# A change to a kernel

A Trainium2 kernel in Tile. Each change is traced through the code before it is run; then its result is given, and at the end why.

## The inputs

From the reference program:

~~~python
kernel_name = 'mk_xattn_seq_d1_seqx_r4_c0a098'
~~~

The reference program's inputs, by name, type and shape:

~~~text
x: float32 [2, 1024, 256]
ctx_768: float32 [2, 154, 192]
L0_xattn_ln1_g: float32 [256]
L0_xattn_ln1_b: float32 [256]
L0_xattn_ln2_g: float32 [256]
L0_xattn_ln2_b: float32 [256]
L0_xattn_ln3_g: float32 [256]
L0_xattn_ln3_b: float32 [256]
L0_xattn_sa_wq: float32 [256, 1024]
L0_xattn_sa_wk: float32 [256, 1024]
L0_xattn_sa_wv: float32 [256, 1024]
L0_xattn_sa_wo: float32 [1024, 256]
L0_xattn_sa_bo: float32 [256]
L0_xattn_ca_wq: float32 [256, 1024]
L0_xattn_ca_wk: float32 [192, 1024]
L0_xattn_ca_wv: float32 [192, 1024]
L0_xattn_ca_wo: float32 [1024, 256]
L0_xattn_ca_bo: float32 [256]
L0_xattn_ff_w1: float32 [256, 2048]
L0_xattn_ff_b1: float32 [2048]
L0_xattn_ff_w2: float32 [1024, 256]
L0_xattn_ff_b2: float32 [256]
~~~

## The kernel

This version passes the check below.

~~~python
from contextlib import ExitStack
import concourse.bass as bass
import concourse.tile as tile
from concourse import mybir
from concourse.masks import make_identity
from concourse._compat import with_exitstack
F32 = mybir.dt.float32
AF = mybir.ActivationFunctionType
ALU = mybir.AluOpType
AX = mybir.AxisListType
P = 128
EPS = 1e-5
@with_exitstack
def tile_transformer_block(ctx: ExitStack, tc: tile.TileContext, a: dict, out: bass.AP):
    nc = tc.nc
    x, cond = a["x"], a["ctx_768"]
    w = {k[len("L0_xattn_"):]: v for k, v in a.items() if k.startswith("L0_xattn_")}
    B, S, D = x.shape
    T, DC = cond.shape[1:]
    DA = w["sa_wq"].shape[1]
    DF = w["ff_w2"].shape[0]
    DH = 64
    NPAIR = DA // (2 * DH)
    HP = NPAIR // 2
    NT = S // P
    GT = 4
    NG = NT // GT
    NC = D // P
    HR = P // 2
    NH = D // HR
    CC = DC // 2
    KP = T // 2
    KB = 32
    NB = -(-T // KB)
    VC = 2 * P
    HB = 512
    QG = 2 * KB
    TP = NB * KB
    NM = P // QG
    QH = S // 2
    GH = QH // QG
    NK = HB // KB
    TG = HB // T
    NF = DF // P
    SH = GH // 2
    TF = 2
    LAG = SH // 2
    scale = DH ** -0.5
    const = ctx.enter_context(tc.tile_pool(name="const", bufs=1))
    one = ctx.enter_context(tc.tile_pool(name="one", bufs=1))
    wpool = ctx.enter_context(tc.tile_pool(name="w", bufs=1))
    p2 = ctx.enter_context(tc.tile_pool(name="p2", bufs=2))
    small = ctx.enter_context(tc.tile_pool(name="small", bufs=4))
    pt_ = ctx.enter_context(tc.tile_pool(name="pt", bufs=2))
    pp_ = ctx.enter_context(tc.tile_pool(name="pp", bufs=6))
    ps_s = ctx.enter_context(tc.tile_pool(name="ps_s", bufs=2, space=bass.MemoryType.PSUM))
    ps_m = ctx.enter_context(tc.tile_pool(name="ps_m", bufs=2, space=bass.MemoryType.PSUM))
    ps_o = ctx.enter_context(tc.tile_pool(name="ps_o", bufs=2, space=bass.MemoryType.PSUM))
    def mm_tile(name):
        return ps_m.tile([P, HB], F32, tag="mm", name=name)
    def sum_tile(name):
        return ps_o.tile([P, HB], F32, tag="po", name=name)
    xt = {
        (b, g): const.tile([P, GT, D], F32, tag=f"x{b}{g}", name=f"x{b}{g}")
        for b in range(B) for g in range(NG)
    }
    def load_x(queue, b, t):
        queue.dma_start(
            out=xt[b, t // GT][:, t % GT:t % GT + 2, :],
            in_=x[b, t * P:(t + 2) * P, :].rearrange("(t p) d -> p t d", p=P),
        )
    names = ["ln1_g", "ln1_b", "ln2_g", "ln2_b", "ln3_g", "ln3_b", "ff_b1"]
    twice = names[:4]
    n_of = {n: w[n].shape[0] // (HR if n in twice else P) for n in names}
    n_rows = sum(n_of.values())
    cols = const.tile([P, n_rows], F32, tag="cols", name="cols")
    row_of, r = {}, 0
    for n in names:
        k = n_of[n]
        row_of[n] = r
        if n.startswith("ln1"):
            n_cols = r + k
        r += k
    rows = pp_.tile([n_rows - n_cols, P], F32, tag="P", name="rows")
    for t in range(0, NT // 2, 2):
        load_x(nc.sync, 0, t)
        load_x(nc.scalar, 0, NT // 2 + t)
    for n in names[:2]:
        for r0 in range(0, P, HR):
            (nc.scalar if n == names[0] else nc.sync).dma_start(
                out=cols[r0:r0 + HR, row_of[n]:row_of[n] + NH],
                in_=w[n].rearrange("(r p) -> p r", p=HR),
            )
    bias = {}
    def load_bias(n):
        bias[n] = one.tile([P, D], F32, tag="bias", name=n)
        nc.sync.dma_start(out=bias[n], in_=w[n].partition_broadcast(P))
    def load_rows(pool, tag, name, src, p, queue=nc.sync):
        c = src.shape[0] // p
        t = pool.tile([p, c, src.shape[1]], F32, tag=tag, name=name)
        queue.dma_start(out=t, in_=src.rearrange("(c p) f -> p c f", p=p))
        return t
    def load_slice(name, c0, n, p):
        own = w[name][:, c0:c0 + n]
        if p != HR:
            return load_rows(wpool, name[3:], f"{name}_{c0}", own, p)
        t = wpool.tile(
            [P, NH, n], F32, tag=name[3:], name=f"{name}_{c0}", bufs=2 if name[3:] == "wq" else 1)
        for r0 in range(0, P, HR):
            nc.sync.dma_start(out=t[r0:r0 + HR], in_=own.rearrange("(c p) f -> p c f", p=HR))
        return t
    wsl, wo = {}, {}
    def load_weights(kind, pr, what):
        if kind == "sa" or what == "q" or what == "k":
            wsl[kind, pr, what] = load_slice(
                f"{kind}_w{what}", pr * P, P, HR if kind == "sa" or what == "q" else CC)
        elif pr % 2 == 0:
            wsl[kind, pr, what] = load_slice(f"{kind}_w{what}", pr * P, VC, CC)
    def load_out(kind):
        wo[kind] = load_rows(const, "wo", kind + "_wo", w[kind + "_wo"], P)
    def load_ahead_parts():
        wo["sa"] = const.tile([P, NPAIR, D], F32, tag="wo", name="sa_wo")
        def tile_of_x(t):
            nc.sync.dma_start(
                out=xt[B - 1, t // GT][:, t % GT, :], in_=x[B - 1, t * P:(t + 1) * P, :])
        def chunk(i):
            nc.sync.dma_start(out=wo["sa"][:, i, :], in_=w["sa_wo"][i * P:(i + 1) * P, :])
        pieces = ([lambda t=t: tile_of_x(t) for t in tile_order("sa")]
                  + [lambda i=i: chunk(i) for i in range(NPAIR)])
        slots = [u * 2 * SH + n for u in range(1, HP + 1) for n in (0, 1, 4, 5)]
        return dict(zip(slots, pieces))
    for what in "qkv":
        load_weights("sa", 0, what)
    for n in names[2:]:
        own = rows[row_of[n] - n_cols:row_of[n] - n_cols + n_of[n], :]
        p = HR if n in twice else P
        for f in range(0, P, p):
            nc.sync.dma_start(out=own[:, f:f + p], in_=w[n].rearrange("(r p) -> r p", p=p))
    cn = []
    for b in range(B):
        cn.append(pp_.tile([KP, 2, DC], F32, tag="P", name=f"cn{b}"))
        nc.sync.dma_start(out=cn[b], in_=cond[b].rearrange("(t p) d -> p t d", p=KP))
    load_bias("sa_bo")
    power = const.tile([P, 2], F32, tag="power", name="power")
    nc.gpsimd.memset(power, -0.5)
    ident = const.tile([P, P], F32, tag="ident", name="ident")
    make_identity(nc, ident)
    ctxT = const.tile([CC, 2, B * TP], F32, tag="ctxT", name="ctxT")
    nc.gpsimd.memset(ctxT, 0.0)
    def turn_rows():
        pt = spare["bank"]("p_rows")
        nc.tensor.transpose(
            pt[:, :n_rows - n_cols], rows, ident[:n_rows - n_cols, :n_rows - n_cols]
        )
        return lambda: nc.scalar.copy(cols[:, n_cols:], pt[:, :n_rows - n_cols])
    def turn_context(b):
        pc = spare["bank"](f"pc{b}")
        for c in range(2):
            for i in range(2):
                nc.tensor.transpose(
                    pc[:CC, c * T + i * KP:c * T + (i + 1) * KP],
                    cn[b][:, i, c * CC:(c + 1) * CC], ident[:KP, :KP],
                )
        return lambda: nc.scalar.copy(
            ctxT[:, :, b * TP:b * TP + T], pc[:CC, :2 * T].rearrange("p (c k) -> p c k", c=2)
        )
    hT, vs, qk, oT = {}, {}, {}, {}
    spare = {"bank": mm_tile, "out": mm_tile}
    added = set()
    def norm_pieces(kind, b, first=False):
        ln = {"sa": "ln1", "ca": "ln2", "ff": "ln3"}[kind]
        g0, b0 = row_of[ln + "_g"], row_of[ln + "_b"]
        st = {}
        nh = NC if kind == "ff" else NH
        order = tile_order(kind)
        def stats(t):
            if t == 0:
                st["hT"] = hT[kind, b] = p2.tile(
                    [P, nh, NC * S // nh], F32, tag="hT", name=f"hT_{ln}_{b}")
            if t % 2 == 0:
                st["mv", t] = small.tile([P, 2, 2], F32, tag="mv", name=f"mv_{ln}_{b}_{t}")
            s6 = small.tile([P, 6], F32, tag="st", name=f"st_{ln}_{b}_{t}")
            nc.vector.bn_stats(s6, xt[b, order[t] // GT][:, order[t] % GT, :])
            nc.vector.bn_aggr(st["mv", t // 2 * 2][:, t % 2, :], s6)
        def deviation(t):
            mv = st["mv", t]
            var = small.tile([P, 2], F32, tag="var", name=f"var_{ln}_{b}_{t}")
            (nc.vector if first else nc.gpsimd).tensor_scalar(
                var, mv[:, :, 1], EPS, 1.0, op0=ALU.add, op1=ALU.mult
            )
            rstd = small.tile([P, 2], F32, tag="rstd", name=f"rstd_{ln}_{b}_{t}")
            nc.gpsimd.tensor_tensor(rstd, var, power, ALU.pow)
            st["rstd", t] = rstd
        def normalize(t):
            rstd = st["rstd", t]
            off = small.tile([P, 2], F32, tag="off", name=f"off_{ln}_{b}_{t}")
            nc.vector.scalar_tensor_tensor(
                off, st["mv", t][:, :, 0], -1.0, rstd, op0=ALU.mult, op1=ALU.mult
            )
            pool, tag = (one, "xn") if narrow(kind, b) and not first else (pp_, "P")
            xn = pool.tile([P, nh, 2, D // nh], F32, tag=tag, name=f"xn_{ln}_{b}_{t}")
            st["xn", t] = xn
            for i in range(2):
                xs = xt[b, order[t + i] // GT][:, order[t + i] % GT, :]
                xs, own = xs.rearrange("p (c d) -> p c d", c=nh), xn[:, :, i, :]
                if kind == "ca" and not narrow(kind, b) or first and i == 1:
                    nc.gpsimd.tensor_scalar(
                        own, xs, rstd[:, i:i + 1], off[:, i:i + 1], op0=ALU.mult, op1=ALU.add)
                else:
                    nc.scalar.activation(
                        own, xs, AF.Identity, bias=off[:, i:i + 1], scale=rstd[:, i:i + 1])
        def turn(t):
            n = 2 if first else 1
            bank = mm_tile if first and t == 2 else spare["bank"]
            ph = [bank(f"ph_{ln}_{b}_{t}_{i}") for i in range(n)]
            for i in range(2 * D // P):
                nc.tensor.transpose(
                    ph[i * n * P // (2 * D)][:, i % (2 * D // P // n) * P:][:, :P],
                    st["xn", t].rearrange("p c i d -> p (c i d)")[:, i * P:(i + 1) * P], ident)
            def store():
                k = NC * 2 * P // nh
                for c in range(nh):
                    own = st["hT"][:, c, t // 2 * k:(t // 2 + 1) * k]
                    turned = ph[c * n // nh][:, c % (nh // n) * k:][:, :k]
                    gain, shift = cols[:, g0 + c:g0 + c + 1], cols[:, b0 + c:b0 + c + 1]
                    if first and c < nh // 2:
                        nc.vector.tensor_scalar(
                            own, turned, gain, shift, op0=ALU.mult, op1=ALU.add
                        )
                    else:
                        nc.scalar.activation(own, turned, AF.Identity, bias=shift, scale=gain)
            return store
        return (
            [lambda t=t: stats(t) for t in range(NT)],
            *([lambda t=t, f=f: f(t) for t in range(0, NT, 2)] for f in (deviation, normalize, turn)),
        )
    def tile_order(kind):
        if kind == "ff":
            return list(range(NT))
        return [t for i in range(NT // 2) for t in (i, NT // 2 + i)]
    def narrow(kind, b):
        return kind == "sa" or kind == "ca" and b < B - 1
    def add_biases(kind, b):
        bo = {"sa": "sa_bo", "ca": "ca_bo", "ff": "ff_b2"}[kind]
        def add(t):
            xs = xt[b, t // GT][:, t % GT, :]
            nc.gpsimd.tensor_tensor(xs, xs, bias[bo], ALU.add)
        later.extend(lambda t=t: add(t) for t in range(NT))
        if b == B - 1 and kind != "ff":
            later.append(lambda: load_bias({"sa": "ca_bo", "ca": "ff_b2"}[kind]))
    def norm_beside(kind, b):
        after = {"sa": None, "ca": "sa", "ff": "ca"}[kind]
        stats, deviation, normalize, turn = norm_pieces(kind, b)
        n = 1 if narrow(kind, b) else 2
        lag = {}
        for fns, first in ((turn, 3), (stats, 0), (deviation, 1), (normalize, 2)):
            for i, fn in enumerate(fns):
                t = i if fns is stats else 2 * i + 1
                lag.setdefault(first + t // n, []).append((fn, fns is turn))
        for k in range(NT // n + 3):
            tiles = tile_order(kind)[k * n:(k + 1) * n]
            needs = [(after, b, half, t) for half in range(2) for t in tiles if after]
            def step(fns=lag[k]):
                done = [fn() for fn, _ in fns]
                return next((fn for fn in done if fn), None)
            side.append((any(turns for _, turns in lag[k]), needs, step))
        if not narrow(kind, b):
            side.append((False, (), lambda: add_biases(kind, b)))
    def two_banks(name):
        return [mm_tile(f"{name}_{r}") for r in range(2)]
    def project_both(pq, wt, h, m, t0=0, n=S // 2, at=0):
        for c in range(NH):
            for f in range(0, P, m):
                for r in range(2):
                    own = slice(r * HR, (r + 1) * HR)
                    nc.tensor.matmul(
                        pq[r][f:f + m, at:at + n], lhsT=wt[own, c, f:f + m],
                        rhs=h[own, c, t0:t0 + n], start=(c == 0), stop=(c == NH - 1),
                        tile_position=(r * HR, f),
                    )
    def take_both(dst, pq, mul=None, t0=0, n=S // 2, shared=False):
        for r in range(2):
            k0, own = r * S // 2 + t0, pq[r][:, :n]
            if mul is not None:
                if shared and r:
                    nc.vector.tensor_scalar(
                        dst[:, k0:k0 + n], own, mul, 1.0, op0=ALU.mult, op1=ALU.mult)
                else:
                    nc.scalar.activation(dst[:, k0:k0 + n], own, AF.Copy, scale=mul)
                continue
            dk = dst.rearrange("p (h n j) -> p n h j", h=2, j=KB)[:, k0 // QG:(k0 + n) // QG]
            own = own.rearrange("p (n h j) -> p n h j", h=2, j=KB)
            if shared and r:
                nc.vector.tensor_copy(dk, own)
            else:
                nc.scalar.copy(dk, own)
    def project_self_values(v, pv, wt, h, i0, n, soon):
        for i in range(i0, i0 + n):
            for c in range(NH):
                for r in range(2):
                    own = slice(r * HR, (r + 1) * HR)
                    nc.tensor.matmul(
                        pv[r][:, i * P:(i + 1) * P], lhsT=h[own, c, i * P:(i + 1) * P],
                        rhs=wt[own, c, :], start=(c == 0), stop=(c == NH - 1),
                        tile_position=(r * HR, 0),
                    )
        def store():
            tiles = [slice(r * GT + i0, r * GT + i0 + n) for r in range(2)]
            for r in range(2):
                nc.scalar.copy(
                    v[:, tiles[r], 0, :],
                    pv[r][:, i0 * P:(i0 + n) * P].rearrange("p (t d) -> p t d", d=P))
            if i0 + n == GT:
                move()
        def other_half():
            nc.sync.dma_start(out=v[:QG, :, 1, :], in_=v[QG:, :, 0, :])
            nc.sync.dma_start(out=v[QG:, :, 1, :], in_=v[:QG, :, 0, :])
        def move():
            if soon:
                other_half()
            else:
                later.append(other_half)
        return store
    def costing(n, fn):
        fn.banks = n
        return fn
    def self_unit(b, pr):
        qk["sa", b, pr] = (
            p2.tile([P, S], F32, tag="QT", name=f"q_sa{b}_{pr}"),
            p2.tile([P, S], F32, tag="KT", name=f"k_sa{b}_{pr}"),
            pt_.tile([P, NT, 2, P], F32, tag="V", name=f"v_sa{b}_{pr}"),
        )
    def self_queries(b, pr, m=KB, t0=0):
        pq = two_banks(f"pq_sa{b}_{pr}")
        project_both(pq, wsl["sa", pr, "q"], hT["sa", b], m, t0, S // 2 - t0)
        return lambda: take_both(qk["sa", b, pr][0], pq, scale, t0, S // 2 - t0)
    def self_pieces(b, pr, parts=1):
        def q():
            self_unit(b, pr)
            return self_queries(b, pr)
        def k():
            pk = two_banks(f"pk_sa{b}_{pr}")
            project_both(pk, wsl["sa", pr, "k"], hT["sa", b], KB)
            return lambda: take_both(qk["sa", b, pr][1], pk)
        return [costing(2, q), costing(2, k)] + value_pieces(b, pr, parts)
    def value_pieces(b, pr, parts, soon=True):
        n = GT // parts
        return [
            costing(2, lambda i=i: project_self_values(
                qk["sa", b, pr][2], two_banks(f"pv_sa{b}_{pr}_{i}"), wsl["sa", pr, "v"],
                hT["sa", b], i * n, n, soon))
            for i in range(parts)
        ]
    def out_piece(kind, b, half, t):
        o = oT[kind, b, half]
        py = spare["out"](f"py_{kind}{b}_{half}_{t}")
        for i in range(HP):
            nc.tensor.matmul(
                py[:, :D], lhsT=o[:, i, t * P:(t + 1) * P], rhs=wo[kind][:, half * HP + i, :],
                start=(i == 0), stop=(i == HP - 1),
            )
        xs = xt[b, t // GT][:, t % GT, :]
        def add():
            nc.vector.tensor_tensor(xs, py[:, :D], xs, ALU.add)
            added.add((kind, b, half, t))
        add.adds = True
        return add
    def scores(u, q, k, g):
        sc = ps_s.tile([P, 2, HB], F32, tag="s", name=f"s_{u}")
        for a4 in range(4):
            a2, h = divmod(a4, 2)
            for j in range(2):
                r = slice(j * DH, (j + 1) * DH)
                c = g * QG + a2 * KB
                nc.tensor.matmul(
                    sc[a4 * KB:(a4 + 1) * KB, j, :], lhsT=q[r, c:c + KB],
                    rhs=k[r, h * HB:(h + 1) * HB], start=True, stop=True,
                    tile_position=(j * DH, a4 * KB),
                )
        return sc
    def exponents(u, sc, st, i):
        pr = pp_.tile([P, 2, HB], F32, tag="P", name=f"p_{u}")
        for j in range(2):
            nc.scalar.activation(
                pr[:, j, :], sc[:, j, :], AF.Exp, bias=st[:, 0, 0, i, j:j + 1],
                accum_out=st[:, 0, 1, i, j:j + 1],
            )
        return pr
    def exchange(st):
        for a4 in range(4):
            o4 = a4 ^ 1
            nc.sync.dma_start(
                out=st[a4 * KB:(a4 + 1) * KB, 1], in_=st[o4 * KB:(o4 + 1) * KB, 0]
            )
    def join(u, st):
        dd = small.tile([P, 2, 4], F32, tag="dd", name=f"dd_{u}")
        neg = st[:, :, 0].rearrange("p s i j -> p s (i j)")
        nc.gpsimd.tensor_tensor(dd[:, 0, :], neg[:, 1, :], neg[:, 0, :], ALU.subtract)
        nc.gpsimd.tensor_tensor(dd[:, 1, :], neg[:, 0, :], neg[:, 1, :], ALU.subtract)
        nc.gpsimd.tensor_scalar(dd, dd, 0.0, 1.0, op0=ALU.min, op1=ALU.mult)
        ee = small.tile([P, 2, 4], F32, tag="ee", name=f"ee_{u}")
        nc.scalar.activation(ee, dd, AF.Exp)
        zz = small.tile([P, 2, 4], F32, tag="zz", name=f"zz_{u}")
        nc.gpsimd.tensor_tensor(zz, ee, st[:, :, 1].rearrange("p s i j -> p s (i j)"), ALU.mult)
        den = small.tile([P, 4], F32, tag="den", name=f"den_{u}")
        nc.gpsimd.tensor_tensor(den, zz[:, 0, :], zz[:, 1, :], ALU.add)
        return ee, den
    def weigh(po, v, pT, t):
        for e in range(2):
            for a2 in range(2):
                r = slice(a2 * QG, (a2 + 1) * QG)
                n = 2 * t + (e ^ a2)
                for j in range(2):
                    nc.tensor.matmul(
                        po[a2][j * DH:(j + 1) * DH, :QH // 2],
                        lhsT=v[r, t, e, j * DH:(j + 1) * DH], rhs=pT[r, j * NK + n, :],
                        start=(t == 0 and e == 0), stop=(t == NT - 1 and e == 1),
                        tile_position=(a2 * QG, j * DH),
                    )
    work, outs = [], []
    side, lates = [], []
    drain = []
    stores, adds = [], []
    later = []
    def run(piece):
        done = piece()
        if done is not None:
            (adds if getattr(done, "adds", False) else stores).append(done)
    def flush(queue):
        for fn in queue:
            fn()
        queue.clear()
    def run_work(n, n_side, bank=None, n_sum=0):
        while n > 0 and work:
            n -= work[0].banks
            run(work.pop(0))
        for _ in range(min(n_side, len(side))):
            needs_bank, needs, fn = side[0]
            if needs_bank and not bank and n <= 0 or not added.issuperset(needs):
                break
            if needs_bank and not bank:
                n -= 1
            spare["bank"] = bank or mm_tile
            run(fn)
            side.pop(0)
        for i in range(min(max(n, 0) + n_sum, len(outs))):
            spare["out"] = mm_tile if i < n else sum_tile
            run(outs.pop(0))
    def out_pieces(kind, b, half, tiles):
        outs.extend(lambda t=t: out_piece(kind, b, half, t) for t in tiles)
    units = [(b, pr) for b in range(B) for pr in range(NPAIR)]
    NU = len(units)
    SA = 2 * SH * NU
    joins, groups, halves = [], [], {}
    def scale_groups(u, st, members):
        ee, den = join(u, st)
        def reciprocals():
            rd = small.tile([P, 4], F32, tag="rd", name=f"rd_{u}")
            nc.vector.reciprocal(rd, den)
            for i, pr in enumerate(members):
                for j in range(2):
                    c = 2 * i + j
                    nc.gpsimd.tensor_scalar(
                        pr[:, j, :], pr[:, j, :], rd[:, c:c + 1], ee[:, 0, c:c + 1],
                        op0=ALU.mult, op1=ALU.mult,
                    )
                groups.append(pr)
        return reciprocals
    def turn_groups(p):
        h, g = divmod(p, SH)
        if g == 0:
            halves[h] = pt_.tile([P, 2 * NK, QH // 2], F32, tag="pT", name=f"pT_{h}")
        for i in range(2):
            c = (2 * g + i) * KB
            nc.vector.transpose(
                halves[h][:, :, c:c + KB], groups.pop(0).rearrange("p j (n k) -> p (j n) k", k=KB)
            )
    def self_values(h, part):
        b, pr = units[h // 2]
        if part == 0:
            bank = sum_tile if h < 2 * NU - 1 else mm_tile
            halves[h, "po"] = [bank(f"po_{h}_{a2}") for a2 in range(2)]
            if pr % HP == 0 and h % 2 == 0:
                oT["sa", b, pr // HP] = pt_.tile([P, HP, S], F32, tag="oT", name=f"o_sa{b}_{pr}")
        po = halves[h, "po"]
        for t in range(NT // 2 * part, NT // 2 * (part + 1)):
            weigh(po, qk["sa", b, pr][2], halves[h], t)
        if part == 0:
            return None
        dst = oT["sa", b, pr // HP][:, pr % HP, (h % 2) * QH:(h % 2 + 1) * QH]
        def store():
            for a2 in range(2):
                nc.scalar.copy(
                    dst.rearrange("p (g a i) -> p g a i", a=2, i=KB)[:, :, a2, :],
                    po[a2][:, :QH // 2].rearrange("p (g i) -> p g i", i=KB),
                )
        return store
    def self_first(p):
        b, pr = units[p // (2 * SH)]
        g = p % (2 * SH)
        q, k, _ = qk["sa", b, pr]
        st = small.tile([P, 2, 2, 2, 2], F32, tag="st8", name=f"st_{p}")
        sc = [scores(f"{p}_{i}", q, k, 2 * g + i) for i in range(2)]
        for i in range(2):
            nc.vector.tensor_reduce(st[:, 0, 0, i, :], sc[i], AX.X, ALU.max, negate=True)
        def then():
            members = [exponents(f"{p}_{i}", sc[i], st, i) for i in range(2)]
            late = scale_groups(*joins.pop(0)) if joins else None
            exchange(st)
            joins.append((p, st, members))
            return late
        return then
    held = []
    def self_beside(ui):
        parts = 2 if 0 < ui < HP else 1
        nxt = self_pieces(*units[ui + 1], parts) if ui + 1 < NU else cross_pieces(*units[0])
        if ui + 1 < NU:
            work.extend(nxt)
        else:
            work.extend(nxt[:1])
            held.extend(nxt[1:])
        if ui >= HP:
            ob, oh = divmod((ui - HP) // HP, 2)
            t0 = (ui % HP) * 2
            out_pieces("sa", ob, oh, tile_order("ca")[t0:t0 + 2])
        if ui == 1:
            norm_beside("sa", 1)
        if ui in (HP, HP + 2):
            add_biases("sa", (ui - HP) // 2)
        if ui == NPAIR + 1:
            norm_beside("ca", 0)
    def load_ahead(p):
        ui, n = divmod(p, 2 * SH)
        for what in "qkv":
            at = {"q": 2, "k": 3, "v": 2 * SH - 1}[what] + 3 * (ui == 0 and what != "v")
            if n != at:
                continue
            if ui + 2 < NU:
                load_weights("sa", units[ui + 2][1], what)
            elif ui + 2 == NU or what == "q":
                load_weights("ca", units[ui + 2 - NU][1], what)
        if p in (SA - 3, SA - 2):
            load_weights("ca", units[p - SA + 4][1], "kq"[p - SA + 3])
    CG = [(t, min(TG, NT - t)) for t in range(0, NT, TG)]
    CA = len(CG) * NU
    crossed, pTc = {}, {}
    def cross_queries(b, pr, m=P, bank=mm_tile):
        q = qk["ca", b, pr, "q"] = p2.tile([P, S], F32, tag="QT", name=f"q_ca{b}_{pr}")
        pq = [bank(f"pq_ca{b}_{pr}_{r}") for r in range(2)]
        project_both(pq, wsl["ca", pr, "q"], hT["ca", b], m)
        return lambda: take_both(q, pq, scale)
    def cross_keys(b, pr, bank=mm_tile):
        k = qk["ca", b, pr, "k"] = p2.tile([P, S], F32, tag="KT", name=f"k_ca{b}_{pr}")
        pk = bank(f"pk_ca{b}_{pr}")
        for c in range(2):
            nc.tensor.matmul(
                pk[:, :T], lhsT=wsl["ca", pr, "k"][:, c, :],
                rhs=ctxT[:, c, b * TP:b * TP + T], start=(c == 0), stop=(c == 1),
            )
        return lambda: nc.scalar.copy(k[:, :T], pk[:, :T])
    def context_values(b, pr):
        v = vs["ca", b, pr // 2] = pt_.tile([P, NM + 2, VC], F32, tag="V", name=f"v_ca{b}_{pr}")
        nc.vector.memset(v[:, NM:, :], 0.0)
        pv = mm_tile(f"pv_ca{b}_{pr}")
        for n, k0 in enumerate((0, TP - P)):
            for c in range(2):
                nc.tensor.matmul(
                    pv[:, n * VC:(n + 1) * VC], lhsT=ctxT[:, c, b * TP + k0:b * TP + k0 + P],
                    rhs=wsl["ca", pr, "v"][:, c, :], start=(c == 0), stop=(c == 1),
                )
        last = P // KB - 1
        def store():
            for n in range(NM):
                own = slice(n * QG, (n + 1) * QG)
                nc.scalar.copy(v[own, n, :], pv[own, :VC])
            nc.scalar.copy(v[last * KB:, NM + last % 2, :], pv[last * KB:, VC:])
            later.insert(0, lambda: [
                nc.sync.dma_start(
                    out=v[(1 - n) * QG:(2 - n) * QG, n, :], in_=v[n * QG:(n + 1) * QG, n, :])
                for n in range(NM)
            ])
            later.insert(1, lambda: [
                nc.sync.dma_start(
                    out=v[a4 * KB:(a4 + 1) * KB, NM + a4 % 2, :],
                    in_=v[last * KB:, NM + last % 2, :])
                for a4 in range(last)
            ])
        return store
    def cross_pieces(b, pr):
        return [costing(2, lambda: cross_queries(b, pr, KB)), costing(1, lambda: cross_keys(b, pr)),
                costing(1, lambda: context_values(b, pr))]
    def cross_first(c):
        ui, n = divmod(c, len(CG))
        b, pr = units[ui]
        t0, nt = CG[n]
        q, k = qk["ca", b, pr, "q"], qk["ca", b, pr, "k"][:, :T]
        sc = ps_s.tile([P, 2, HB], F32, tag="s", name=f"sc_{c}")
        for i in range(nt):
            for j in range(2):
                r = slice(j * DH, (j + 1) * DH)
                nc.tensor.matmul(
                    sc[:, j, i * T:(i + 1) * T], lhsT=q[r, (t0 + i) * P:(t0 + i + 1) * P],
                    rhs=k[r, :], start=True, stop=True,
                )
        neg = small.tile([P, 2, 4], F32, tag="zz", name=f"neg_{c}")
        nc.vector.tensor_reduce(
            neg[:, :, :nt], sc[:, :, :nt * T].rearrange("p j (i k) -> p j i k", k=T), AX.X, ALU.max,
            negate=True,
        )
        def then():
            pr_ = pp_.tile([P, 2, TG, NB * KB], F32, tag="P", name=f"p_{c}")
            nc.gpsimd.memset(pr_[:, :, :, T:], 0.0)
            den = small.tile([P, 2, TG], F32, tag="den", name=f"den_{c}")
            for j in range(2):
                for i in range(nt):
                    nc.scalar.activation(
                        pr_[:, j, i, :T], sc[:, j, i * T:(i + 1) * T], AF.Exp,
                        bias=neg[:, j, i:i + 1], accum_out=den[:, j, i:i + 1],
                    )
            def late():
                rden = small.tile([P, 2, TG], F32, tag="rden", name=f"rden_{c}")
                nc.vector.reciprocal(rden[:, :, :nt], den[:, :, :nt])
                for j in range(2):
                    for i in range(nt):
                        nc.gpsimd.tensor_scalar(
                            pr_[:, j, i, :T], pr_[:, j, i, :T], rden[:, j, i:i + 1], 1.0,
                            op0=ALU.mult, op1=ALU.mult,
                        )
                crossed[c] = pr_
            return late
        return then
    def cross_turn(c):
        ui, n = divmod(c, len(CG))
        t0, nt = CG[n]
        pr_ = crossed.pop(c)
        for j in range(2):
            nc.vector.transpose(
                pTc["ring"][:, ui % 3, :, j, t0 * KB:(t0 + nt) * KB].rearrange(
                    "p n (i q) -> p i n q", q=KB),
                pr_[:, j, :nt, :].rearrange("p i (n k) -> p i n k", k=KB),
            )
    def cross_regroup(c):
        ui, n = divmod(c - len(CG) - 2, len(CG))
        if n != 0 or not 0 <= ui < NU:
            return
        for a2 in range(2):
            for a4 in range(P // KB):
                half, e = divmod(a4, 2)
                own = slice(a4 * KB, (a4 + 1) * KB)
                src = slice((2 * half + a2) * KB, (2 * half + a2 + 1) * KB)
                blocks = pTc["ring"][src, ui % 3, :2 * NM].rearrange("p (m e) j q -> p m e (j q)", e=2)
                nc.sync.dma_start(
                    out=pTc["pairs"][own, a2].rearrange("p m j q -> p m (j q)"), in_=blocks[:, :, e])
    def cross_values(ui, a2):
        b, pr = units[ui]
        v, v0 = vs["ca", b, pr // 2], pr % 2 * P
        if a2 == 0 and pr % HP == 0:
            oT["ca", b, pr // HP] = pt_.tile([P, HP, S], F32, tag="oT", name=f"o_ca{b}_{pr}")
        quarters = (a2, 2 + a2)
        po = {a4: (mm_tile if a2 else sum_tile)(f"poc_{ui}_{a4}") for a4 in quarters}
        for m in range(NM + 1):
            for a4 in quarters:
                r0 = a4 // 2 * QG
                r = slice(r0, r0 + QG)
                for j in range(2):
                    nc.tensor.matmul(
                        po[a4][j * DH:(j + 1) * DH, :NT * KB],
                        lhsT=v[r, m + a2 * (m == NM), v0 + j * DH:v0 + (j + 1) * DH],
                        rhs=pTc["pairs"][r, a2, m, j] if m < NM else
                        pTc["ring"][r, ui % 3, NB - 1, j, :],
                        start=(m == 0), stop=(m == NM),
                        tile_position=(r0, j * DH),
                    )
        dst = oT["ca", b, pr // HP][:, pr % HP, :].rearrange(
            "p (t a q) -> p t a q", a=P // KB, q=KB)
        def store():
            for a4 in quarters:
                nc.vector.tensor_copy(
                    dst[:, :, a4, :], po[a4][:, :NT * KB].rearrange("p (t q) -> p t q", q=KB)
                )
        return store
    def cross_beside(ui):
        if ui == 2:
            norm_beside("ca", B - 1)
        if ui > HP + 1:
            ob, oh = divmod((ui - HP - 2) // HP, 2)
            t0 = ((ui - HP - 2) % HP) * 2
            out_pieces("ca", ob, oh, (t0, t0 + 1))
        if ui == NU - 4:
            norm_beside("ff", 0)
    def cross_drain(c):
        n = c - 2
        if 0 <= n < CA:
            cross_turn(n)
    def cross_weigh(c):
        ui, n = divmod(c - 2 * len(CG) - 1, len(CG))
        if n == 0 and 0 <= ui < NU:
            for part in range(2):
                run(lambda: cross_values(ui, part))
            flush(stores)
    NBL = NT // TF
    FF = B * NBL * NF
    gated, sums = [], {}
    def hold_gated():
        wf = pt_.tile([P, 2 * NK, QH // 2], F32, tag="pT", name="wf").rearrange("p a b -> p (a b)")
        n1, n2 = NC * 2 * DF, NF * D
        w1 = wf[:, :n1].rearrange("p (c f) -> p c f", c=NC)
        w2 = wf[:, n1:n1 + n2].rearrange("p (f d) -> p f d", f=NF)
        pTc["pairs"] = wf[:, n1 + n2:n1 + n2 + 2 * NM * 2 * NT * KB].rearrange(
            "p (a m j q) -> p a m j q", a=2, m=NM, j=2)
        def part1(c, f):
            nc.sync.dma_start(out=w1[:, c, f:f + HB], in_=w["ff_w1"][c * P:(c + 1) * P, f:f + HB])
        def part2(f):
            nc.sync.dma_start(
                out=w2[:, f:f + 2, :],
                in_=w["ff_w2"][f * P:(f + 2) * P, :].rearrange("(f p) d -> p f d", p=P),
            )
        parts = [lambda c=c, f=f: part1(c, f) for c in range(NC) for f in range(0, 2 * DF, HB)]
        parts.extend(lambda f=f: part2(f) for f in range(0, NF, 2))
        return w1, w2, parts
    def gate_slot(k):
        blk, f = divmod(k, NF)
        b, t0 = divmod(blk * TF, NT)
        b1 = row_of["ff_b1"]
        h = hT["ff", b]
        if f == 0:
            sums[blk, "u"] = pt_.tile([P, NF, TF * P], F32, tag="V", name=f"u{blk}")
        pa = ps_s.tile([P, 2, HB], F32, tag="s", name=f"pa{k}")
        for half in (1, 0):
            for c in range(NC):
                nc.tensor.matmul(
                    pa[:, half, :TF * P],
                    lhsT=w1[:, c, half * DF + f * P:half * DF + (f + 1) * P],
                    rhs=h[:, c, t0 * P:(t0 + TF) * P], start=(c == 0), stop=(c == NC - 1),
                )
        gate = pp_.tile([P, TF * P], F32, tag="P", name=f"gate{k}")
        nc.scalar.activation(
            gate, pa[:, 1, :TF * P], AF.Gelu, bias=cols[:, b1 + NF + f:b1 + NF + f + 1]
        )
        nc.vector.scalar_tensor_tensor(
            sums[blk, "u"][:, f, :], pa[:, 0, :TF * P], cols[:, b1 + f:b1 + f + 1], gate,
            op0=ALU.add, op1=ALU.mult,
        )
        gated.append(k)
    def sum_slot():
        k = gated.pop(0)
        blk, f = divmod(k, NF)
        b, t0 = divmod(blk * TF, NT)
        if f == 0:
            sums[blk] = [sum_tile(f"pf{blk}_{i}") for i in range(TF)]
        for i in range(TF):
            nc.tensor.matmul(
                sums[blk][i][:, :D], lhsT=sums[blk, "u"][:, f, i * P:(i + 1) * P], rhs=w2[:, f, :],
                start=(f == 0), stop=(f == NF - 1),
            )
        if f < NF - 1:
            return None
        def store():
            n = TF if blk < B * NBL - 1 else 1
            for i in range(0, TF, n):
                for t in range(t0 + i, t0 + i + n):
                    xs = xt[b, t // GT][:, t % GT, :]
                    nc.vector.tensor_tensor(xs, sums[blk][t - t0][:, :D], xs, ALU.add)
                t = t0 + i
                (nc.scalar if i else nc.sync).dma_start(
                    out=out[b, t * P:(t + n) * P, :].rearrange("(t p) d -> p t d", p=P),
                    in_=xt[b, t // GT][:, t % GT:t % GT + n, :],
                )
        return store
    with tc.manual_schedule():
        stats, deviation, normalize, turn = norm_pieces("sa", 0, True)
        spare["bank"] = sum_tile
        def emit(*pieces):
            for piece in pieces:
                run(piece)
            flush(stores)
        self_unit(*units[0])
        own = [ps_s.tile([P, 2, HB], F32, tag="s", name=f"first_{r}") for r in range(2)]
        banks = {"q": [own[r][:, 0, :] for r in range(2)], "k": [own[r][:, 1, :] for r in range(2)]}
        def part(what, i):
            at = banks[what] if i < 2 else banks["k2"]
            project_both(at, wsl["sa", 0, what], hT["sa", 0], P, i * P, P, i % 2 * P)
        def take(what, i):
            at = banks[what] if i < 2 else banks["k2"]
            take_both(qk["sa", 0, 0]["qk".index(what)], at, scale if what == "q" else None,
                      i * P, 2 * P, shared=True)
        for _ in range(27):
            nc.tensor.transpose(own[0][:, 1, :P], ident, ident)
        emit(stats[0], stats[1], deviation[0])
        emit(stats[2], stats[3], normalize[0], deviation[1], stats[4], normalize[1])
        copies = [turn[0](), turn[1]()]
        copies[0]()
        part("q", 0)
        part("k", 0)
        emit(stats[5], deviation[2])
        copies[1]()
        emit(stats[6], normalize[2], stats[7], deviation[3])
        copies = turn[2]()
        part("q", 1)
        emit(normalize[3])
        copies()
        part("k", 1)
        copies = turn[3]()
        banks["k2"] = two_banks("first_k")
        part("k", 2)
        copies()
        take("q", 0)
        take("k", 0)
        part("k", 3)
        take("k", 2)
        ahead = load_ahead_parts()
        ahead[0] = lambda: load_weights("sa", units[1][1], "k")
        ahead[1] = lambda: load_weights("sa", units[1][1], "q")
        side.append((True, (), turn_rows))
        side.extend((True, (), lambda b=b: turn_context(b)) for b in range(B))
        work.append(costing(2, lambda: self_queries(*units[0], P, 2 * P)))
        work.extend(value_pieces(*units[0], 2, False))
        for p in range(SA):
            if p % (2 * SH) == 0:
                self_beside(p // (2 * SH))
            if p == SA - SH:
                work.extend(held)
                held.clear()
            then = self_first(p)
            flush(stores)
            late = then()
            if p >= LAG:
                turn_groups(p - LAG)
            flush(adds)
            if late:
                late()
            if later and (p < 2 * SH * HP or p % (2 * SH) in (2, 4, 6)):
                later.pop(0)()
            if p in ahead:
                ahead[p]()
            load_ahead(p)
            h, hg = divmod(p, SH)
            if h == 0 or hg < LAG:
                run_work(2 if p < SA - SH else 1, h % 2 or h == 0, sum_tile)
                if p == LAG:
                    load_weights("sa", units[1][1], "v")
            else:
                run(lambda: self_values(h - 1, hg - LAG))
        for c in range(CA):
            if c == 0:
                pTc["ring"] = pt_.tile(
                    [P, 2 * NK, QH // 2], F32, tag="pT", name="pT_ca"
                ).rearrange("p a b -> p (a b)")[:, :3 * 2 * NB * NT * KB].rearrange(
                    "p (u n j q) -> p u n j q", u=3, n=NB, j=2)
            if c == SH + 1:
                out_pieces("sa", B - 1, 1, tile_order("ca"))
                outs.append(lambda: load_out("ca"))
            if c == SH + 1:
                w1, w2, parts = hold_gated()
                add_biases("ca", 0)
                others = later[:] + [lambda: None] * (len(parts) - len(later))
                later[:] = [fn for pair in zip(parts, others) for fn in pair] + others[len(parts):]
            ui, n = divmod(c, len(CG))
            nxt = units[ui + 1] if ui + 1 < NU else None
            if n == 0:
                cross_beside(ui)
            elif n == 1 and 1 <= ui < NU - 2:
                load_weights("ca", units[ui + 2][1], "q")
            elif n == 2:
                for i, what in ((2, "k"), (1, "v")):
                    if 1 < ui + i < NU:
                        load_weights("ca", units[ui + i][1], what)
            if c == 0:
                run(lambda: cross_keys(*nxt))
            flush(adds)
            then = cross_first(c)
            flush(stores)
            if c == 1:
                turn_groups(SA - 2)
            if n == 1 and ui > 1 and nxt:
                run(lambda: cross_keys(*nxt, sum_tile))
                flush(stores)
            flush(drain)
            flush(lates)
            lates.append(then())
            if c == 0:
                drain.append(scale_groups(*joins.pop(0)))
            if c == 2:
                turn_groups(SA - 1)
            cross_drain(c)
            if c == 1:
                run(lambda: cross_queries(*nxt))
            elif c == 2:
                run(lambda: cross_queries(*units[2], bank=sum_tile))
            elif c == 3:
                run(lambda: self_values(2 * NU - 1, 0))
            elif c == 4:
                run(lambda: self_values(2 * NU - 1, 1))
                run(lambda: cross_keys(*nxt, sum_tile))
            elif n == 0 and ui:
                if nxt:
                    run(lambda: cross_queries(*nxt))
                run_work(0, 1, sum_tile)
            elif n == 1:
                run_work(0, 1, n_sum=1)
                if ui % 2 == 0:
                    run(lambda: context_values(*units[ui]))
                run_work(1, 0)
                flush(adds)
                flush(stores)
                cross_weigh(c)
            elif n == 2:
                run_work(0, 1, sum_tile)
                if len(outs) > 2:
                    run_work(2, 0)
            cross_regroup(c)
            for _ in range(min(2, len(later))):
                later.pop(0)()
        for k in range(FF):
            c = CA + k
            flush(adds)
            gate_slot(k)
            flush(stores)
            flush(lates)
            if k == 3 * len(CG) - 1:
                norm_beside("ff", B - 1)
            cross_drain(c)
            cross_weigh(c)
            cross_regroup(c)
            if k == 0:
                out_pieces("ca", B - 1, 0, range(NT - 2 * TF, NT))
            if k == len(CG) + 1:
                out_pieces("ca", B - 1, 1, range(NT))
            if k > len(CG) + 1:
                for _ in range(min(2, len(gated) - 1)):
                    run(sum_slot)
                flush(stores)
            run_work(2, 1)
            if later:
                later.pop(0)()
        while gated:
            run(sum_slot)
            flush(stores)
_INS = [
    "x", "ctx_768",
    "L0_xattn_ln1_g", "L0_xattn_ln1_b", "L0_xattn_ln2_g", "L0_xattn_ln2_b",
    "L0_xattn_ln3_g", "L0_xattn_ln3_b",
    "L0_xattn_sa_wq", "L0_xattn_sa_wk", "L0_xattn_sa_wv", "L0_xattn_sa_wo", "L0_xattn_sa_bo",
    "L0_xattn_ca_wq", "L0_xattn_ca_wk", "L0_xattn_ca_wv", "L0_xattn_ca_wo", "L0_xattn_ca_bo",
    "L0_xattn_ff_w1", "L0_xattn_ff_b1", "L0_xattn_ff_w2", "L0_xattn_ff_b2",
]
def kernel(**inputs):
    import numpy as _np
    import concourse.bacc as _bacc
    from concourse.bass_utils import run_bass_kernel_spmd as _run
    nc = _bacc.Bacc("TRN2", target_bir_lowering=False, num_devices=1)
    arrays, args = {}, {}
    for name in _INS:
        v = _np.ascontiguousarray(inputs[name])
        arrays[f"in_{name}_dram"] = v
        args[name] = nc.dram_tensor(
            f"in_{name}_dram", v.shape, mybir.dt.from_np(v.dtype), kind="ExternalInput"
        ).ap()
    shape = arrays["in_x_dram"].shape
    out = nc.dram_tensor("out_0_dram", shape, F32, kind="ExternalOutput").ap()
    with tile.TileContext(nc) as tc:
        tile_transformer_block(tc, args, out)
    r = _run(nc, [arrays], core_ids=[0])
    return r.results[0]["out_0_dram"]
~~~

## The check

Each version is built for the chip and then run in the instruction-level simulator with its race detector on. The run must end, and the outputs must be finite and agree with the reference within bounds. A version can fail by a data race, a semaphore race, a deadlock, NaN or inf, wrong values, a read of memory that it has not written, or a refusal by the build. The simulator fills memory that was never written with NaN and refuses most reads of bytes that still belong to an earlier tile. Tile gives a tile its slot at its first write; tiles of one tag take their slots in the order in which the code first writes them, while other ready work may be reordered; a deadlock over slots is found when the kernel is built.

## Change 1, to the kernel above

~~~diff
--- before.py
+++ after.py
@@ -165,7 +165,7 @@
             ctxT[:, :, b * TP:b * TP + T], pc[:CC, :2 * T].rearrange("p (c k) -> p c k", c=2)
         )
     hT, vs, qk, oT = {}, {}, {}, {}
-    spare = {"bank": mm_tile, "out": mm_tile}
+    spare = {"bank": mm_tile, "out": mm_tile, "turned": False}
     added = set()
     def norm_pieces(kind, b, first=False):
         ln = {"sa": "ln1", "ca": "ln2", "ff": "ln3"}[kind]
@@ -203,7 +203,7 @@
             for i in range(2):
                 xs = xt[b, order[t + i] // GT][:, order[t + i] % GT, :]
                 xs, own = xs.rearrange("p (c d) -> p c d", c=nh), xn[:, :, i, :]
-                if kind == "ca" and not narrow(kind, b) or first and i == 1:
+                if not narrow(kind, b) or first and i == 1:
                     nc.gpsimd.tensor_scalar(
                         own, xs, rstd[:, i:i + 1], off[:, i:i + 1], op0=ALU.mult, op1=ALU.add)
                 else:
@@ -223,7 +223,7 @@
                     own = st["hT"][:, c, t // 2 * k:(t // 2 + 1) * k]
                     turned = ph[c * n // nh][:, c % (nh // n) * k:][:, :k]
                     gain, shift = cols[:, g0 + c:g0 + c + 1], cols[:, b0 + c:b0 + c + 1]
-                    if first and c < nh // 2:
+                    if spare["turned"] or first and c < nh // 2:
                         nc.vector.tensor_scalar(
                             own, turned, gain, shift, op0=ALU.mult, op1=ALU.add
                         )
@@ -869,12 +869,12 @@
                 run(lambda: cross_keys(*nxt))
             flush(adds)
             then = cross_first(c)
+            if n == 1 and ui > 1 and nxt:
+                run(lambda: cross_keys(*nxt, sum_tile))
+                stores.insert(0, stores.pop())
             flush(stores)
             if c == 1:
                 turn_groups(SA - 2)
-            if n == 1 and ui > 1 and nxt:
-                run(lambda: cross_keys(*nxt, sum_tile))
-                flush(stores)
             flush(drain)
             flush(lates)
             lates.append(then())
@@ -895,9 +895,12 @@
             elif n == 0 and ui:
                 if nxt:
                     run(lambda: cross_queries(*nxt))
+                run_work(0, 1)
+            elif n == 1:
+                spare["turned"] = True
                 run_work(0, 1, sum_tile)
-            elif n == 1:
-                run_work(0, 1, n_sum=1)
+                flush(stores)
+                run_work(0, 0, n_sum=1)
                 if ui % 2 == 0:
                     run(lambda: context_values(*units[ui]))
                 run_work(1, 0)
@@ -905,29 +908,32 @@
                 flush(stores)
                 cross_weigh(c)
             elif n == 2:
-                run_work(0, 1, sum_tile)
+                run_work(0, 1, sum_tile if ui == HP - 1 else None)
                 if len(outs) > 2:
                     run_work(2, 0)
             cross_regroup(c)
             for _ in range(min(2, len(later))):
                 later.pop(0)()
+        spare["turned"] = False
         for k in range(FF):
             c = CA + k
             flush(adds)
             gate_slot(k)
             flush(stores)
             flush(lates)
-            if k == 3 * len(CG) - 1:
+            if k == 3 * len(CG):
                 norm_beside("ff", B - 1)
+            if k == 0:
+                out_pieces("ca", B - 1, 0, range(NT - 2 * TF, NT))
+            if k == 1:
+                run_work(2, 0)
             cross_drain(c)
             cross_weigh(c)
             cross_regroup(c)
-            if k == 0:
-                out_pieces("ca", B - 1, 0, range(NT - 2 * TF, NT))
-            if k == len(CG) + 1:
+            if k == len(CG) + 2:
                 out_pieces("ca", B - 1, 1, range(NT))
             if k > len(CG) + 1:
-                for _ in range(min(2, len(gated) - 1)):
+                for _ in range(min(2, len(gated) - (1 if k < FF - 2 else 2))):
                     run(sum_slot)
                 flush(stores)
             run_work(2, 1)
~~~

### Trace

1. The hunks, in order.
- `spare` gains the key `"turned": False`.
- `normalize`: every norm that is not `narrow` (ca 1, ff 0, ff 1) now uses `nc.gpsimd.tensor_scalar` from `xt` into `xn` (pp_, tag "P", 6 slots).
- `turn`/`store`: with `spare["turned"]` set, the PSUM banks go to `hT` through VectorE.
- Cross loop: `cross_keys(*nxt, sum_tile)` moves ahead of `flush(stores)`, and its store goes to the front.
- n == 0 sides lose their bank. n == 1 sides get `sum_tile`, a flush, then one out with `sum_tile`. n == 2 sides have a bank only when `ui == HP - 1`.
- FF loop: ff 1 norm at k = 9, `out_pieces` for (ca,1,0) ahead of `cross_weigh`, a new `run_work(2, 0)` at k == 1 ahead of `cross_weigh`, (ca,1,1) at k = 5, and a changed `sum_slot` count.

2. Sizes. `k[r, h * HB:...]` for h in 0,1 gives S = 1024, NT = 8. The turn banks fit D = 256 (NC 2, NH 4). `context_values` covers four 32-key blocks plus a fifth, so NB = 5, TP = 160. TG = 512 // T is then 3 and CG has 3 entries: (0,3), (3,3), (6,2). `load_ahead_parts` pairs 4·HP slots with 8 + NPAIR pieces, which matches at HP = 4, NPAIR = 8. B is taken as 2. Then NU = 16, CA = 48, and the `wf` sum 6·DF + 2048 = 8192 gives DF = 1024, NF = 8, FF = 64.

3. Are the new operands legal? The GpSimd normalize reads and writes SBUF only, with `[P,1]` scalars written by earlier code. The turned store has one PSUM input and pointer scalars from `cols`; the Trainium skill's PSUM page allows VectorE one PSUM tensor input and does not count pointer scalars. The output is fp32 SBUF. This closes.

4. Does the moved `cross_keys` block on ps_o (2 slots)? At c = 7, 10, 13, … the pending stores come from the n == 0 trip: `cross_queries`, which uses mm tiles. `run_work(0, 1)` there has no bank and n = 0, so a turn step breaks out at `needs_bank and not bank and n <= 0`. No sum tile is pending, so the ScalarE key copy put first waits on nothing behind it. `wk` for ui+1 was loaded at n == 2 of ui-1. This closes.

5. Does `hT["ca", 1]` fill in time? The norm is queued at c = 6. Step 0 runs at c = 6; step 1 breaks at c = 7 because tiles 1 and 5 are not added, and runs at c = 8; step 2 at c = 9. Step 3 waits at c = 10 for tiles 3 and 7 and runs at c = 11 (ui = 3, `sum_tile`). Steps 4, 5, 6 run at c = 13, 16, 19, and the biases are queued at c = 20. The first reader is `cross_queries` for unit 8 at c = 21. This closes.

6. Does ff 0 come in time, and do the "P" slots suffice? Steps 0, 1, 2 run at c = 36, 37, 38. Step 3 is blocked at 39 to 42 and runs at 43; step 4 runs at 46. xn0 is written at c = 38 and turned at c = 43, with five `p_c` tiles (39 to 43) between. The next xn is the sixth following write and comes after `turn` in the same step, so six slots suffice even taken in rotation. `gate_slot(0)` reads tiles 0 and 1, stored at c = 43. Steps 5 and 6 run at k = 0 and 1, well before k = 16 reads tiles 4 and 5. This closes.

7. n == 1 banks, example c = 19: key bank flushed, turn bank flushed by the new `flush(stores)`, one sum out, the mm bank of `context_values`, one mm out, then `flush(adds)` and `flush(stores)` before `cross_weigh(c)`. Every mm and sum tile has its reader emitted before `cross_values` takes four more. This closes.

8. FF, k = 0 (c = 48). `out_pieces("ca", B - 1, 0, range(NT - 2 * TF, NT))` queues four outs. `cross_weigh(48)` has divmod(41, 3) = (13, 2) and does nothing. `run_work(2, 1)` runs step 5 with one mm bank and one out with the other. Even without a side it could take only two outs, so at least two remain; here it is three.

9. FF, k = 1 (c = 49). `flush(adds)`, `gate_slot(1)`, `flush(stores)` free both mm tiles. Then the new `run_work(2, 0)`: `work` is empty, n = 2, and i < n chooses `mm_tile` for both outs. The matmuls of tiles 5 and 6 fill both slots of ps_m (`bufs=2`). Their only readers, `nc.vector.tensor_tensor(xs, py[:, :D], xs, ALU.add)`, go into `adds` and are not emitted.

10. Does anything emit those adds before the next mm tile? `cross_drain(49)` calls `cross_turn(47)` only. `cross_weigh(49)`: divmod(49 - 7, 3) = (14, 0), so it acts. In general c = CA + 1 gives len(CG)·(NU - 2), so this does not hang on the inferred sizes. Part 0 takes two sum tiles. Part 1 has a2 = 1, hence `mm_tile` for two tiles, whose first matmuls need the slots held by outs 5 and 6. Then `flush(stores)` emits the `nc.vector.tensor_copy` of part 1. The adds are emitted only at k = 2 by `flush(adds)`.

11. Following the cycle: the part 1 matmul on TensorE waits for the release of out 5's bank. That release waits for add 5 on VectorE. Add 5 stands behind the part 1 copy on VectorE, and that copy waits for the part 1 matmul. The Trainium skill's PSUM page states that VectorE's queue is strict FIFO, so a later add cannot pass. Could the scheduler lift the ready add over the copy? The block is under `tc.manual_schedule()`, whose body is not printed; its name and the hand placement of every flush indicate that written order is kept. If so, the cycle is closed.

12. Remaining places. The (ca,1,1) outs are queued at k = 5, after unit 15 is weighed at k = 4. At k ≥ FF - 2 the `sum_slot` count keeps two gated entries and the final `while gated` drains them. The ff 1 norm at k = 9 is still far ahead of k = 32. These close.

13. Weighing: the only fault found is the new `run_work(2, 0)` at k == 1, which leaves both mm banks waiting on unemitted VectorE adds while `cross_values(14, 1)` asks for two more and its copies are queued first. It recurs on every build that keeps written order. The forecast is a deadlock over PSUM slots, found at build; the doubt is whether the scheduler may move the adds forward.

Verdict before the run: it deadlocks (chance of passing: 14 in 100).

### Result

The version deadlocked.

~~~text
DeadlockException: Deadlock detected!
Tile poc_14_1_13885 (needed by I-13887, InstMatmult from kernel.py::666) is waiting for a slot of tag 'mm' of pool 'ps_m' (bufs=2); all of that tag's slots are held by py_ca1_0_5_13859, py_ca1_0_6_13864.
If the tiles on a line above must be live at the same time, raise bufs= for their tag or give some of them another tag.
  line 967, in kernel: with tile.TileContext(nc) as tc:
~~~

## Trying a fix

Steps 9 to 11 found this fault: `py_ca1_0_5` and `py_ca1_0_6` hold both `mm` slots (`bufs=2`) when `poc_14_1` asks for one. A repair can emit their adds before `cross_weigh(c)`; a flush beside the new `run_work(2, 0)` keeps the early outs.

~~~diff
--- before.py
+++ after.py
@@ -928,4 +928,5 @@
             if k == 1:
                 run_work(2, 0)
+                flush(adds)
             cross_drain(c)
             cross_weigh(c)
~~~

The two adds now stand ahead of part 1 of `cross_values(14, ...)` on VectorE and wait only for matmuls already written, so both banks come free. The later `run_work(2, 1)` at k = 1 takes two fresh banks, emptied at k = 2, before unit 15 is weighed at k = 4. The (ca,1,1) outs run at k = 5 to 8, ahead of the norm at k = 9. The remaining risk is a later fault hidden by this build error. Chance of passing: 88 in 100.

The patched version passed the check.

The run confirms that the build orders all instructions and that the outputs agree; the patched version was not run on a chip. The patch cures the fault: the two adds are written before the next taker of the banks. It keeps the early outs and gives up only the chance to write these adds after the copies of `cross_values`. Moving `run_work(2, 0)` behind `cross_weigh(c)` would probably also serve, though no run shown tests it; it would take back the early place of these outs.

## Why change 1 failed

When every slot of a tag is held and the engines keep written order, the last reader of the tile whose slot is needed next must be written before any work on that reader's engine that waits, directly or through another engine, for the new tile. The rule follows from the code and the build's answer. Before the change, `cross_weigh(c)` came ahead of `run_work(2, 1)`, and the next trip opened with `flush(adds)`, so no out piece of the feed-forward loop held a bank across `cross_weigh(c)`.

On a chip. The build stops while the instructions are being ordered, so no program exists and nothing reaches a chip.

The trace in hindsight. Steps 9 to 11 decided it and hold. Step 2 rested on inferred sizes; the tile names of the message agree with B = 2 and NU = 16, while DF does not matter here. Step 11 guessed that `tc.manual_schedule()` keeps written order; the result shows that the adds were not moved ahead to free the slots. The places closed in step 12 agree with the patched version, which keeps those lines and passes.

To carry over. When a change runs bank-taking pieces earlier under a manual schedule, count the slots of that tag. Where later takers need more slots than are free, check that the deferred reader of each tile whose slot they need is emitted before any work on that reader's engine that waits for those takers.
